# A change to a kernel

A Trainium2 kernel in raw Bass. Each change is traced through the code before it is run; then its result is given, and at the end why.

## The reference

~~~python
import numpy as np
import jax
import jax.numpy as jnp
def _softmax(x, axis=-1):
    return jax.nn.softmax(x, axis=axis)
def _gelu(x):
    return jax.nn.gelu(x, approximate=True)
def _silu(x):
    return jax.nn.silu(x)
def _sigmoid(x):
    return jax.nn.sigmoid(x)
def _layernorm(x, axis=-1, eps=1e-05):
    m = jnp.mean(x, axis=axis, keepdims=True)
    v = jnp.var(x, axis=axis, keepdims=True)
    return (x - m) / jnp.sqrt(v + eps)
def _scatter_add(tgt, idx, src, axis=0):
    return tgt.at[idx].add(src)
def _segment_sum(src, seg, n):
    return jax.ops.segment_sum(src, seg, n)
kernel_name = 'mk_seq_preln_d1_jaxref_r8_da3bb0'
def setup_inputs(seed: int=0):
    np.random.seed(seed)
    _w = jnp.asarray
    def _L0_attn_setup():
        import jax, jax.numpy as jnp
        import numpy as np
        D_MODEL = 128
        NUM_HEADS = 16
        OMEGA_0 = 30.0
        D_K = D_MODEL // NUM_HEADS
        def _siren_uniform(key, shape, fan_in, omega_0=OMEGA_0):
            bound = np.sqrt(6.0 / fan_in) / omega_0
            return jax.random.uniform(key, shape, minval=-bound, maxval=bound, dtype=jnp.float32)
        key = jax.random.key(seed)
        ks = jax.random.split(key, 9)
        B, S = (2, 256)
        x = jax.random.normal(ks[0], (B, S, D_MODEL), dtype=jnp.float32)
        Wq = _siren_uniform(ks[1], (D_MODEL, D_MODEL), D_MODEL)
        bq = _siren_uniform(ks[2], (D_MODEL,), D_MODEL)
        Wk = _siren_uniform(ks[3], (D_MODEL, D_MODEL), D_MODEL)
        bk = _siren_uniform(ks[4], (D_MODEL,), D_MODEL)
        Wv = _siren_uniform(ks[5], (D_MODEL, D_MODEL), D_MODEL)
        bv = _siren_uniform(ks[6], (D_MODEL,), D_MODEL)
        Wo = _siren_uniform(ks[7], (D_MODEL, D_MODEL), D_MODEL)
        bo = _siren_uniform(ks[8], (D_MODEL,), D_MODEL)
        return {'x': x, 'Wq': Wq, 'bq': bq, 'Wk': Wk, 'bk': bk, 'Wv': Wv, 'bv': bv, 'Wo': Wo, 'bo': bo}
    _L0_attn_in = _L0_attn_setup()
    def _L0_ffn_setup():
        import jax, jax.numpy as jnp
        import numpy as np
        B, S, H, I, E_ROUTED, TOP_K = (8, 256, 128, 256, 8, 2)
        def _expert(x, Wg, Wu, Wd):
            return jax.nn.silu(x @ Wg.T) * (x @ Wu.T) @ Wd.T
        key = jax.random.key(seed)
        ks = jax.random.split(key, 9)
        s = 0.02
        return {'x': jax.random.normal(ks[0], (B, S, H), dtype=jnp.float32), 'Wg_s': jax.random.normal(ks[1], (I, H), dtype=jnp.float32) * s, 'Wu_s': jax.random.normal(ks[2], (I, H), dtype=jnp.float32) * s, 'Wd_s': jax.random.normal(ks[3], (H, I), dtype=jnp.float32) * s, 'Wg': jax.random.normal(ks[4], (E_ROUTED, I, H), dtype=jnp.float32) * s, 'Wu': jax.random.normal(ks[5], (E_ROUTED, I, H), dtype=jnp.float32) * s, 'Wd': jax.random.normal(ks[6], (E_ROUTED, H, I), dtype=jnp.float32) * s, 'Wr': jax.random.normal(ks[7], (E_ROUTED, H), dtype=jnp.float32) * s, 'rb': jnp.zeros((E_ROUTED,), dtype=jnp.float32)}
    _L0_ffn_in = _L0_ffn_setup()
    _d = {'L0_attn_x': _L0_attn_in['x'], 'L0_attn_Wq': _L0_attn_in['Wq'], 'L0_attn_bq': _L0_attn_in['bq'], 'L0_attn_Wk': _L0_attn_in['Wk'], 'L0_attn_bk': _L0_attn_in['bk'], 'L0_attn_Wv': _L0_attn_in['Wv'], 'L0_attn_bv': _L0_attn_in['bv'], 'L0_attn_Wo': _L0_attn_in['Wo'], 'L0_attn_bo': _L0_attn_in['bo'], 'L0_ffn_Wg_s': _L0_ffn_in['Wg_s'], 'L0_ffn_Wu_s': _L0_ffn_in['Wu_s'], 'L0_ffn_Wd_s': _L0_ffn_in['Wd_s'], 'L0_ffn_Wg': _L0_ffn_in['Wg'], 'L0_ffn_Wu': _L0_ffn_in['Wu'], 'L0_ffn_Wd': _L0_ffn_in['Wd'], 'L0_ffn_Wr': _L0_ffn_in['Wr'], 'L0_ffn_rb': _L0_ffn_in['rb']}
    _x0 = _d['L0_attn_x']
    _d['L0_attn_x'] = jax.random.normal(jax.random.fold_in(jax.random.key(seed), 1), (8, 512, 128), dtype=_x0.dtype)
    del _x0
    return _d
def reference(L0_attn_x, L0_attn_Wq, L0_attn_bq, L0_attn_Wk, L0_attn_bk, L0_attn_Wv, L0_attn_bv, L0_attn_Wo, L0_attn_bo, L0_ffn_Wg_s, L0_ffn_Wu_s, L0_ffn_Wd_s, L0_ffn_Wg, L0_ffn_Wu, L0_ffn_Wd, L0_ffn_Wr, L0_ffn_rb):
    def _L0_attn_ref(x, Wq, bq, Wk, bk, Wv, bv, Wo, bo):
        import jax, jax.numpy as jnp
        import numpy as np
        D_MODEL = 128
        NUM_HEADS = 16
        OMEGA_0 = 30.0
        D_K = D_MODEL // NUM_HEADS
        def _siren_uniform(key, shape, fan_in, omega_0=OMEGA_0):
            bound = np.sqrt(6.0 / fan_in) / omega_0
            return jax.random.uniform(key, shape, minval=-bound, maxval=bound, dtype=jnp.float32)
        B, S, _ = x.shape
        scale = np.sqrt(D_K).astype(np.float32)
        def proj(W, b):
            y = jnp.einsum('bsd,ed->bse', x, W) + b
            return y.reshape(B, S, NUM_HEADS, D_K).transpose(0, 2, 1, 3)
        Q = proj(Wq, bq)
        K = proj(Wk, bk)
        V = proj(Wv, bv)
        logits = jnp.einsum('bhqd,bhkd->bhqk', Q, K) / scale
        attn = jnp.sin(OMEGA_0 * logits)
        out = jnp.einsum('bhqk,bhkd->bhqd', attn, V)
        out = out.transpose(0, 2, 1, 3).reshape(B, S, D_MODEL)
        return jnp.einsum('bsd,ed->bse', out, Wo) + bo
    def _L0_ffn_ref(x, Wg_s, Wu_s, Wd_s, Wg, Wu, Wd, Wr, rb):
        import jax, jax.numpy as jnp
        import numpy as np
        B, S, H, I, E_ROUTED, TOP_K = (8, 256, 128, 256, 8, 2)
        def _expert(x, Wg, Wu, Wd):
            return jax.nn.silu(x @ Wg.T) * (x @ Wu.T) @ Wd.T
        shared = _expert(x, Wg_s, Wu_s, Wd_s)
        logits = jnp.einsum('bsh,eh->bse', x, Wr) + rb
        probs = jax.nn.sigmoid(logits)
        scores, idx = jax.lax.top_k(probs, TOP_K)
        cw = (jax.nn.one_hot(idx, E_ROUTED, dtype=x.dtype) * scores[..., None]).sum(-2)
        out = shared
        for e in range(E_ROUTED):
            out = out + cw[..., e:e + 1] * _expert(x, Wg[e], Wu[e], Wd[e])
        return out
    x = L0_attn_x
    x = x + _L0_attn_ref(_layernorm(x, axis=-1), L0_attn_Wq, L0_attn_bq, L0_attn_Wk, L0_attn_bk, L0_attn_Wv, L0_attn_bv, L0_attn_Wo, L0_attn_bo)
    x = x + _L0_ffn_ref(_layernorm(x, axis=-1), L0_ffn_Wg_s, L0_ffn_Wu_s, L0_ffn_Wd_s, L0_ffn_Wg, L0_ffn_Wu, L0_ffn_Wd, L0_ffn_Wr, L0_ffn_rb)
    return x
_drawn_inputs = setup_inputs
def setup_inputs(seed=0):
    import zlib
    import numpy as np
    out = dict(_drawn_inputs(seed))
    spreads = {'L0_ffn_rb': (0.0, 0.8)}
    factors = {'L0_attn_Wq': 7.256,
     'L0_attn_bq': 8.0,
     'L0_attn_Wk': 7.384,
     'L0_attn_bk': 8.0,
     'L0_attn_Wv': 7.331,
     'L0_attn_bv': 8.0,
     'L0_attn_Wo': 7.152,
     'L0_attn_bo': 8.0,
     'L0_ffn_Wg_s': 6.649,
     'L0_ffn_Wu_s': 6.455,
     'L0_ffn_Wd_s': 6.399,
     'L0_ffn_Wg': 8.0,
     'L0_ffn_Wu': 8.0,
     'L0_ffn_Wd': 8.0,
     'L0_ffn_Wr': 8.0}
    for name, (base, spread) in spreads.items():
        noise = np.random.default_rng([zlib.crc32(name.encode()), seed]).standard_normal(out[name].shape)
        drawn = base * np.exp(spread * noise) if base else spread * noise
        out[name] = jnp.asarray(drawn.astype(out[name].dtype))
    for name, factor in factors.items():
        out[name] = (out[name] * factor).astype(out[name].dtype)
    return out
~~~

## The kernel

This version passes the check below. Parts that the changes do not touch are left out, as marked.

~~~python
from contextlib import ExitStack
import numpy as np
import concourse.bass as bass
from concourse import mybir
ALU = mybir.AluOpType
ACT = mybir.ActivationFunctionType
AX = mybir.AxisListType
F32 = mybir.dt.float32
F16 = mybir.dt.float16
U32 = mybir.dt.uint32
I32 = mybir.dt.int32
P = 128
ROWS, SEQ, DM = 8, 512, 128
# ... lines 14 to 16 left out
EXP, HID, CH = 9, 256, 2
ROUTED = EXP - 1
# ... lines 19 to 22 left out
KSCALE = 8.0
QSCALE = (GRID / KSCALE) * 30.0 / (np.sqrt(DK) * 2.0 * np.pi)
SIN_SCALE = -float(np.nextafter(np.float32(2.0 * np.pi / GRID), np.float32(0.0)))
PAIRS = HEADS // 2
SUM_ROW, BACK_ROW = 24, 25
def two_halves(hi, lo):
    bits = np.array([lo, hi], np.float16).view(np.float32)
    return float(bits[0])
TWO_MAGIC_Q = two_halves(MAGIC_Q, MAGIC_Q)
TWO_MAGIC_K = two_halves(MAGIC_K, MAGIC_K)
TWO_BACK_K = -two_halves(-MAGIC_K, -MAGIC_K)
XSCALE, WSCALE = 256.0, 64.0
HSCALE = 16.0
# ... lines 36 to 41 stand in the diff
RING = 4
LAG = 4
LAST_SUMS = {0: 14, 2: 15}
TAIL = ROWS * SLOTS
TAIL_SUMS = {0: 14, 1: 15}
S_XT1, S_COPYX1, S_Q, S_SCALEQ, S_K, S_SCALEK, S_V = 1, 2, 3, 4, 8, 9, 11
S_QHI, S_QLO, S_KHI, S_PLACEV, S_KLO, S_KNEG = 5, 6, 10, 13, 16, 17
S_STOREQ, S_LOADQ, S_STOREK, S_LOADK = 7, 12, 18, 23
S_STATS1, S_AGGR1, S_POW1, S_APPLY1, S_ADDBO = 27, 28, 28, 29, 31
S_COPYO, S_OUT, S_RES, S_STATS2, S_AGGR2, S_POW2, S_APPLY2, S_XHI, S_XLO = 3, 6, 7, 8, 9, 9, 11, 14, 15
S_XT2, S_COPYX2, S_ROUTE, S_LOGIT, S_TANH, S_TOP, S_CHOOSE = 16, 17, 19, 20, 20, 21, 22
S_PREFIX, S_DISPATCH, S_SCATTER = 23, 24, 27
E_COPYO, E_OUT, E_RES, E_POW2, E_APPLY2, E_XS = 1, 3, 3, 4, 5, 5
E_XT2, E_COPYX2, E_ROUTE, E_LOGIT, E_TANH, E_TOP = 9, 9, 11, 11, 11, 12
E_TILES = 12
PREP_FIRST, PREP_EVERY = 12, 4
ROUTE_GROUPS = [(0, 1), (2, 3), (4, 5), (6,)]
DENSE = 7
GROUP_OF = {j: g for g, rows in enumerate(ROUTE_GROUPS) for j in rows}
# ... lines 61 to 67 stand in the diff
def scatter_slot(g, k):
    return SLOTS * (ROUTE_GROUPS[g][-1] + 1) + S_SCATTER + k
SCATTERS = [2 * TT * len(rows) for rows in ROUTE_GROUPS]
SHARED, SPARSE, FULL = "shared", "sparse", "full"
def plan():
    shared = [(SLOTS * (j + 1) + S_COPYX2 + 3, (SHARED, j, t, None)) for j in range(ROWS - 1) for t in range(TT)]
    sparse = [(scatter_slot(g, SCATTERS[g]) + 6, (SPARSE, g, i, None)) for g in range(len(ROUTE_GROUPS)) for i in range(GTILES[g])]
    tiles, slots = [], []
    for a in range(SLOTS + 1, TAIL, 2):
        urgent = shared and a >= SLOTS * (shared[0][1][1] + 2) + 24
        queue = shared if urgent else sparse if sparse and sparse[0][0] <= a else shared
        if queue and queue[0][0] <= a:
            tiles.append(queue.pop(0)[1])
# ... lines 81 to 83 left out
    a = TAIL
    while sparse or late or dense:
        ready = sparse and sparse[0][0] <= a
        if late and not (ready and (a - TAIL) % 2):
            tiles.append(late.pop(0))
            slots.append(a)
        elif a >= TAIL + E_TILES and dense and not (ready and (a - TAIL) % 2):
            tiles.append(dense.pop(0))
            slots.append(a)
        elif ready:
            tiles.append(sparse.pop(0)[1])
            slots.append(a)
        a += 1
    return tiles, slots
TILES, GU_SLOT = plan()
NT = len(TILES)
# ... lines 100 to 106 stand in the diff
HID_SLOT = [a + 1 if a < TAIL else a for a in GU_SLOT]
ROUTED_TILES = [i for i, tile in enumerate(TILES) if tile[0] == SPARSE]
RANK = {i: r for r, i in enumerate(ROUTED_TILES)}
D_MAIN = sum(a < TAIL + 2 for a in D_SLOT)
GU_MAIN = sum(a < TAIL + 2 for a in GU_SLOT)
LAST_TILE = {}
for _i, _tile in enumerate(TILES):
    LAST_TILE[_tile[:2]] = _i
END = D_SLOT[-1] + 1
def load_slots():
    sparse, full = [], []
    for r, i in enumerate(ROUTED_TILES):
        a = scatter_slot(TILES[i][1], 0)
        if r >= WR:
            a = max(a, D_SLOT[ROUTED_TILES[r - WR]] + 1)
        sparse.append(max(a, sparse[-1]) if sparse else a)
    for e in range(ROUTED):
        full.append(TAIL - SLOTS // 2 if e < WF else D_SLOT[TILES.index((FULL, DENSE, TT - 1, e - WF))])
    return sparse, full
LOAD_SLOT, FULL_SLOT = load_slots()
def row_slots():
    out = []
    for r, i in enumerate(ROUTED_TILES):
        g = TILES[i][1]
        a = scatter_slot(g, SCATTERS[g]) + 1
        if r >= XT:
            a = max(a, GU_SLOT[ROUTED_TILES[r - XT]] + 1)
# ... lines 134 to 136 left out
Y_SLOT = [D_SLOT[i] + 1 for i in ROUTED_TILES]
LAST_RANK = [RANK[LAST_TILE[SPARSE, g]] for g in range(len(ROUTE_GROUPS))]
def gather_slots():
    taken = {scatter_slot(g, k) for g in range(len(ROUTE_GROUPS)) for k in range(SCATTERS[g])}
    out = []
    for g in range(len(ROUTE_GROUPS)):
        a, mine = Y_SLOT[LAST_RANK[g]] + 2, []
        while len(mine) < SCATTERS[g]:
            if a not in taken:
                mine.append(a)
                taken.add(a)
            a += 1
        out.append(mine)
# ... lines 150 to 160 left out
GU_AT, D_AT, HID_AT = at(GU_SLOT), at(D_SLOT), at(HID_SLOT)
# ... lines 162 to 177 left out
def sine_attention_moe_kernel(nc, x, wq, bq, wk, bk, wv, bv, wo, bo, wgu, wd, wr, rb, ident, out):
    with ExitStack() as ctx:
        def sb(name, shape, dt=F32):
            return ctx.enter_context(nc.sbuf_tensor(name, shape, dt))
        def ps(name, shape):
            return ctx.enter_context(nc.psum_tensor(name, shape, F32))
        def sem(name):
            return ctx.enter_context(nc.semaphore(name))
        def sems(name, n):
            return [sem(f"{name}{i}") for i in range(n)]
        def dram(name, shape, dt):
            return nc.dram_tensor(name, shape, dt, kind="Internal").ap()
# ... lines 190 to 193 left out
        x_all = sb("x_all", [P, ROWS * TT * DM])
        keys = [sb(f"keys{i}", [P, PAIRS, SEQ], F16) for i in range(2)]
        queries = [sb(f"queries{i}", [P, PAIRS, SEQ], F16) for i in range(2)]
# ... lines 197 to 199 left out
        wq_s, wk_s, wv_s, wo_s, id_s = (sb(n, [P, DM]) for n in ("wq_s", "wk_s", "wv_s", "wo_s", "id_s"))
        id16, upper, ones = (sb(n, [P, P], F16) for n in ("id16", "upper", "ones"))
        bv_s, bo_s = sb("bv_s", [P, DM]), sb("bo_s", [P, DM])
        bq_s, bk_s, bqs, bks = (sb(n, [P, 1]) for n in ("bq_s", "bk_s", "bqs", "bks"))
        wr_s, wr64, rb_s = sb("wr_s", [P, ROUTED]), sb("wr64", [P, ROUTED]), sb("rb_s", [P, ROUTED])
        wr_hi, wr_lo = sb("wr_hi", [P, ROUTED], F16), sb("wr_lo", [P, ROUTED], F16)
        stats = [sb(f"stats{i}", [P, TT, 6]) for i in range(2)]
        mv = [sb(f"mv{i}", [P, TT, 2]) for i in range(2)]
        var_eps = [sb(f"var_eps{i}", [P, TT]) for i in range(2)]
        rstd = [sb(f"rstd{i}", [P, TT]) for i in range(2)]
        minus_half = sb("minus_half", [P, TT])
        xn, xs = sb("xn", [P, TT, DM]), sb("xs", [P, TT, DM])
        xn_t = sb("xn_t", [P, SEQ])
        qf, kf = sb("qf", [P, SEQ]), sb("kf", [P, SEQ])
        q_parts, k_parts, k_minus = (sb(n, [P, 2, SEQ], F16) for n in ("q_parts", "k_parts", "k_minus"))
        o_t = sb("o_t", [P, SEQ])
        x_pack = [sb(f"x_pack{i}", [P, TT, 2 * DM], F16) for i in range(4)]
        x2_t = [sb(f"x2_t{i}", [P, 2 * SEQ], F16) for i in range(2)]
        w_shared = sb("w_shared", [P, 2 * WCOLS], F16)
        w_ring = [sb(f"w_ring{i}", [P, 2 * WCOLS], F16) for i in range(WR)]
        w_full = [sb(f"w_full{i}", [P, 2 * WCOLS], F16) for i in range(WF)]
# ... lines 221 to 228 stand in the diff
        zeros = sb("zeros", [P, 2 * DM], F16)
        logit, tanh_z = sb("logit", [P, TT, ROUTED]), sb("tanh_z", [P, TT, ROUTED])
        prob, rest = sb("prob", [P, TT, PAD]), sb("rest", [P, TT, PAD])
        top8, wanted = sb("top8", [P, TT, 8]), sb("wanted", [P, TT, 8])
        mask = [sb(f"mask{i}", [P, MAXN + 1, ROUTED], F16) for i in range(2)]
        weight = [sb(f"weight{i}", [P, MAXN, ROUTED]) for i in range(2)]
        place = [[sb(f"place{i}{c}", [P, MAXN], U32) for c in "ab"] for i in range(len(ROUTE_GROUPS))]
        share = [[sb(f"share{i}{c}", [P, MAXN]) for c in "ab"] for i in range(len(ROUTE_GROUPS))]
        expert = [sb(f"expert{i}", [P, MAXT], I32) for i in range(len(ROUTE_GROUPS))]
        spread, whole = sb("spread", [P, ROUTED]), sb("whole", [P, ROUTED])
        scan = [sb(f"scan{i}", [P, 2 * ROUTED]) for i in range(4)]
        before = sb("before", [P, ROUTED])
        pos, chosen = sb("pos", [P, MAXN, ROUTED]), sb("chosen", [P, MAXN, ROUTED])
        far, both = sb("far", [P, MAXN]), sb("both", [P, MAXN])
        is_far, far_w, near_w = (sb(n, [P, MAXN, ROUTED]) for n in ("is_far", "far_w", "near_w"))
        tile_no, started, passed = sb("tile_no", [P, MAXT]), sb("started", [P, MAXT, ROUTED]), sb("passed", [P, MAXT])
        lane = sb("lane", [P, P])
        q_three, k_three = (dram(n, (P, 3, SEQ), F16) for n in ("q_three", "k_three"))
        q_four, k_four = (dram(n, (P, 4, SEQ), F16) for n in ("q_four", "k_four"))
        w_dram = dram("w_dram", (ROUTED, P, 2 * WCOLS), F16)
        x_sorted = [dram(f"x_sorted{i}", (MAXT * P, 2 * DM), F16) for i in range(2)]
        y_sorted = [dram(f"y_sorted{i}", (MAXT * P, DM), F32) for i in range(2)]
        ld_x0, ld_x1, ld_x, ld_id, ld_qk, ld_wv, ld_small, ld_wo, ld_r = (
            sem(n) for n in ("ld_x0", "ld_x1", "ld_x", "ld_id", "ld_qk", "ld_wv", "ld_small", "ld_wo", "ld_r"))
        zeroed, lanes, consts, table_step = sem("zeroed"), sem("lanes"), sem("consts"), sem("table_step")
        magic_step, magic_rows, bias_ready = sem("magic_step"), sem("magic_rows"), sem("bias_ready")
        staged, w_hi_ready, w_split, w_stored = sems("staged", 2), sem("w_hi_ready"), sem("w_split"), sem("w_stored")
        stats_done, mv_done, var_ready, rstd_ready = (
            sems(n, 2) for n in ("stats_done", "mv_done", "var_ready", "rstd_ready"))
        xn_ready, xs_ready, x_hi_ready, pack_ready = (sem(n) for n in ("xn_ready", "xs_ready", "x_hi_ready", "pack_ready"))
        res_ready = sem("res_ready")
        xt1_done, xt_ready = sem("xt1_done"), sem("xt_ready")
        q_done, k_done, v_done = sem("q_done"), sem("k_done"), sem("v_done")
        qf_ready, kf_ready, v_ready = sem("qf_ready"), sem("kf_ready"), sem("v_ready")
        q_hi_ready, k_hi_ready = sem("q_hi_ready"), sem("k_hi_ready")
        q_split, k_split, k_negated = sem("q_split"), sem("k_split"), sem("k_negated")
        q_stored, k_stored = sem("q_stored"), sem("k_stored")
        q_first, k_first, q_loaded, k_loaded = sem("q_first"), sem("k_first"), sem("q_loaded"), sem("k_loaded")
        scored, sined, summed = sem("scored"), sem("sined"), sem("summed")
        o_ready, y_done, x1_done = sem("o_ready"), sem("y_done"), sem("x1_done")
        xt2_done, x2t_ready = sem("xt2_done"), sem("x2t_ready")
        r_done, logit_ready, tanh_ready = sem("r_done"), sem("logit_ready"), sem("tanh_ready")
        top_step, mask_ready, weight_ready = sem("top_step"), sem("mask_ready"), sem("weight_ready")
        ranked, pos_ready, place_step, places_ready, experts_ready, shares_ready = (
# ... lines 273 to 280 stand in the diff
        def x_tile(b, t):
            return x_all[:, (b * TT + t) * DM:(b * TT + t + 1) * DM]
        block = ctx.enter_context(nc.Block())
        def gu_bank(i):
            return g_banks[i % BANKS] if i >= GU_MAIN else g_ps[:, :]
        def d_bank(i):
            return (d_banks[i % BANKS] if i >= D_MAIN else d_ps[:, :])[:, 0:DM]
        def scattered_by(g):
            return 16 * (GATHERS_BEFORE[g] + SCATTERS[g])
        @block.sync
        def _(sync):
            x_tiles = x.rearrange("b (t p) d -> p b t d", p=P)
            out_rows = out.rearrange("b (t p) d -> p b t d", p=P)
# ... lines 294 to 302 left out
            def store_q(n):
# ... lines 304 to 307 left out
                hi, lo = (q_parts[:, i:i + 1, :] for i in range(2))
                sync.dma_start(q_four[:, 0:2], hi.broadcast_to([P, 2, SEQ])).then_inc(q_stored, 16)
                sync.dma_start(q_four[:, 2:4], lo.broadcast_to([P, 2, SEQ])).then_inc(q_stored, 16)
                sync.dma_start(q_three[:, 0:2], hi.broadcast_to([P, 2, SEQ])).then_inc(q_stored, 16)
                sync.dma_start(q_three[:, 2:3], lo).then_inc(q_stored, 16)
# ... lines 313 to 324 left out
            def stage_weights(e):
                if e >= 2:
                    sync.wait_ge(w_split, e - 1)
                mine = stage[e % 2]
                sync.dma_start(mine[:, 0:2 * HID], wgu[e]).then_inc(staged[e % 2], 16)
                sync.dma_start(mine[:, 2 * HID:].rearrange("p (c n) -> p c n", c=CH),
                               wd[e].rearrange("(c p) n -> p c n", p=P)).then_inc(staged[e % 2], 16)
            def store_weights(e):
                sync.wait_ge(w_split, e + 1)
                sync.dma_start(w_dram[e - 1], w_ring[(e - 1) % WR][:, :]).then_inc(w_stored, 16)
            def load_rows(r):
                _, g, tile, _ = TILES[ROUTED_TILES[r]]
                sync.wait_ge(scattered, scattered_by(g))
                if r >= XT:
                    sync.wait_ge(gu_done, ROUTED_TILES[r - XT] + 1)
                sync.dma_start_transpose(xt[r % XT][:, :, :], x_sorted[g % 2][tile * P:(tile + 1) * P, :]).then_inc(xt_loaded[r % XT], 16)
            def load_weights(r):
# ... lines 342 to 345 left out
                if r >= WR:
                    sync.wait_ge(down_done, ROUTED_TILES[r - WR] + 1)
                e = sync.value_load(expert[g][0:1, tile:tile + 1], min_val=0, max_val=ROUTED - 1)
                sync.dma_start(w_ring[r % WR][:, :], w_dram[bass.ds(e, 1)].rearrange("o p n -> p (o n)")).then_inc(w_loaded[r % WR], 16)
            def load_full(e):
                if e >= WF:
                    sync.wait_ge(down_done, TILES.index((FULL, DENSE, TT - 1, e - WF)) + 1)
                sync.dma_start(w_full[e % WF][:, :], w_dram[e]).then_inc(f_loaded[e % WF], 16)
            def clear(i):
                sync.wait_ge(zeroed, 1)
                sync.dma_start(x_sorted[i].rearrange("(t p) n -> p t n", p=P),
                               zeros[:, :].unsqueeze(1).broadcast_to([P, MAXT, 2 * DM])).then_inc(cleared, 16)
            def store_y(r):
# ... lines 359 to 363 left out
                sync.wait_ge(d_read, i + 1)
# ... lines 365 to 368 left out
            def store_last(t):
                sync.wait_ge(d_read, TILES.index((FULL, DENSE, t, ROUTED - 1)) + 1)
# ... lines 371 to 386 left out
            for a in range(END + 1):
                b, s = divmod(a, SLOTS)
                for r in ROWS_AT.get(a, ()):
                    load_rows(r)
                for r in LOAD_AT.get(a, ()):
                    load_weights(r)
                for e in FULL_AT.get(a, ()):
                    load_full(e)
                for r in Y_AT.get(a, ()):
# ... lines 396 to 429 left out
        def _(pe):
            def xt1(n):
# ... lines 432 to 437 left out
                for t in range(TT):
                    mm = pe.transpose(r_ps[:, t * P:(t + 1) * P], xn[:, t, :], id_s[:, :])
                mm.then_inc(xt1_done, 1)
# ... lines 441 to 449 left out
            def project_v(n, bank):
                if n:
                    pe.wait_ge(kf_ready, n + 1)
                for t in range(TT):
                    mm = pe.matmul(bank[:, t * P:(t + 1) * P], xn_t[:, t * P:(t + 1) * P], wv_s[:, :],
                                   start=True, stop=True)
                mm.then_inc(v_done, 1)
            def scores(b, u):
# ... lines 458 to 470 left out
                for i in range(2):
                    rows = slice(64 * i, 64 * i + 64)
                    mm = pe.matmul(score[h][:, i, :], keys[b % 2][rows, 2 * j + h, kt * P:(kt + 1) * P],
                                   queries[b % 2][rows, 2 * j + h, :], start=True, stop=True)
                mm.then_inc(scored, 1)
            def sum_values(b, k):
# ... lines 477 to 482 left out
                for i in range(PER):
                    h = (j * PER + i) * 32
                    mm = pe.matmul(o_ps[32 * i:32 * i + 32, :], vals[b % 2][:, kt, h:h + 32], attn[k % RING][:, i, :],
                                   start=(k == 0), stop=(k == UNITS - 1))
                mm.then_inc(summed, 1)
            def project_out(j):
# ... lines 489 to 494 left out
                for t in range(TT):
                    mm = pe.matmul(r_ps[:, t * P:(t + 1) * P], o_t[:, t * P:(t + 1) * P], wo_s[:, :],
                                   start=True, stop=True)
                mm.then_inc(y_done, 1)
            def xt2(j):
# ... lines 500 to 502 left out
                turned_rows = r_ps[:, :].bitcast(F16)
                for half in range(2):
                    for t in range(TT):
                        mm = pe.transpose(turned_rows[:, half * SEQ + t * P:half * SEQ + (t + 1) * P],
                                          x_pack[j % 4][:, t, half * DM:(half + 1) * DM], id16[:, :])
                mm.then_inc(xt2_done, 1)
            def route(j):
                pe.wait_ge(x2t_ready, j + 1)
                x_t = x2_t[j % 2]
                for t in range(TT):
                    here = r_ps[:, t * ROUTED:(t + 1) * ROUTED]
                    hi, lo = (x_t[:, half * SEQ + t * P:half * SEQ + (t + 1) * P] for half in range(2))
                    pe.matmul(here, hi, wr_hi[:, :], start=True, stop=False)
                    pe.matmul(here, hi, wr_lo[:, :], start=False, stop=False)
                    pe.matmul(here, lo, wr_hi[:, :], start=False, stop=False)
                    mm = pe.matmul(here, lo, wr_lo[:, :], start=False, stop=True)
                mm.then_inc(r_done, 1)
            def ranks(g):
# ... lines 521 to 527 left out
                for t in range(t0, MAXN):
                    later = MAXN - t
                    mm = pe.matmul(r_ps[:, (t + 1) * ROUTED:(MAXN + 1) * ROUTED].rearrange("p (t e) -> p t e", e=ROUTED), ones[:, :],
                                   picked[:, t:t + 1, :].broadcast_to([P, later, ROUTED]),
                                   start=False, stop=(later == 1), skip_group_check=True)
                mm.then_inc(ranked, 1)
            def gate_up(i):
                kind, row, t, e = TILES[i]
                if kind == SPARSE:
                    r = RANK[i]
                    pe.wait_ge(xt_loaded[r % XT], 16 * (r // XT + 1))
                    pe.wait_ge(w_loaded[r % WR], 16 * (r // WR + 1))
                    w = w_ring[r % WR]
                    hi, lo = xt[r % XT][:, 0, :], xt[r % XT][:, 1, :]
                else:
                    pe.wait_ge(x2t_ready, row + 1)
                    if kind == FULL:
                        pe.wait_ge(f_loaded[e % WF], 16 * (e // WF + 1))
                        w = w_full[e % WF]
                    else:
                        pe.wait_ge(w_split, 1)
                        w = w_shared
                    hi, lo = (x2_t[row % 2][:, half * SEQ + t * P:half * SEQ + (t + 1) * P] for half in range(2))
                if i >= GU_MAIN + BANKS - 1:
                    pe.wait_ge(hid_ready, i - BANKS + 1)
                elif i:
                    pe.wait_ge(hid_ready, min(i, GU_MAIN))
# ... lines 555 to 561 stand in the diff
                mm.then_inc(gu_done, 1)
            def down(i):
                kind, row, t, e = TILES[i]
                if kind == SPARSE:
# ... lines 566 to 584 stand in the diff
            pe.wait_ge(ld_qk, 64)
            pe.wait_ge(xt_ready, 1)
            project_k(0, score[0][:, 0, :])
            project_q(0, score[0][:, 1, :])
            pe.wait_ge(ld_wv, 16)
            project_v(0, score[1][:, 0, :])
            pe.wait_ge(ld_wo, 16)
            pe.wait_ge(consts, 3)
            for a in range(END + 1):
                b, s = divmod(a, SLOTS)
                tail = a - TAIL
                if b < ROWS:
                    scores(b, s)
# ... lines 598 to 603 left out
                for i in D_AT.get(a, ()):
                    down(i)
                for i in GU_AT.get(a, ()):
# ... lines 607 to 632 left out
        def _(act):
# ... lines 634 to 660 left out
            def copy_x2(j):
                act.wait_ge(xt2_done, j + 1)
                act.activation(x2_t[j % 2][:, :], r_ps[:, :].bitcast(F16), ACT.Copy).then_inc(x2t_ready, 1)
# ... lines 664 to 666 left out
            def silu(i):
                act.wait_ge(gu_done, i + 1)
                if i >= 2:
                    act.wait_ge(hid_ready, i - 1)
                act.activation(gate[i % 2][:, :], gu_bank(i)[:, 0:HID], ACT.Silu, scale=UNSCALE).then_inc(gate_ready, 1)
# ... lines 672 to 684 left out
            def store_first_q():
                act.wait_ge(q_split, 1)
                hi, lo = (q_parts[:, i:i + 1, :] for i in range(2))
                act.dma_start(q_four[:, 0:2], hi.broadcast_to([P, 2, SEQ])).then_inc(q_stored, 16)
                act.dma_start(q_four[:, 2:4], lo.broadcast_to([P, 2, SEQ])).then_inc(q_stored, 16)
                act.dma_start(q_three[:, 0:2], hi.broadcast_to([P, 2, SEQ])).then_inc(q_stored, 16)
                act.dma_start(q_three[:, 2:3], lo).then_inc(q_stored, 16)
# ... lines 692 to 702 left out
            for a in range(END + 1):
                b, s = divmod(a, SLOTS)
                tail = a - TAIL
                if b < ROWS:
                    sine(b, s)
                for i in HID_AT.get(a, ()):
# ... lines 709 to 730 left out
        def _(dve):
# ... lines 732 to 735 left out
            def norm_aggr(n, which):
# ... lines 737 to 743 left out
                else:
                    dve.tensor_scalar(var_eps[1][:, :], mv[1][:, :, 1], EPS, 1.0 / XSCALE ** 2, ALU.add, ALU.mult).then_inc(var_ready[1], 1)
            def norm_first(n, tiles):
# ... lines 747 to 749 left out
                for t in tiles:
                    ins = dve.tensor_scalar(xn[:, t, :], x_tile(n, t), mv[0][:, t, 0:1], rstd[0][:, t:t + 1], ALU.subtract, ALU.mult)
                ins.then_inc(xn_ready, 1)
            def norm_second(n, tiles):
                dve.wait_ge(rstd_ready[1], n + 1)
                for t in tiles:
                    ins = dve.tensor_scalar(xs[:, t, :], x_tile(n, t), mv[1][:, t, 0:1], rstd[1][:, t:t + 1], ALU.subtract, ALU.mult)
# ... lines 757 to 771 left out
            def q_lo(n):
                dve.wait_ge(q_hi_ready, n + 1)
                dve.tensor_tensor(q_parts[:, 1, :], qf[:, :], q_parts[:, 0, :], ALU.subtract).then_inc(q_split, 1)
# ... lines 775 to 777 left out
                    dve.wait_ge(k_stored, 64 * n)
                dve.tensor_copy(k_parts[:, 0, :], kf[:, :]).then_inc(k_hi_ready, 1)
            def k_lo(n):
                dve.wait_ge(k_hi_ready, n + 1)
                dve.tensor_tensor(k_parts[:, 1, :], kf[:, :], k_parts[:, 0, :], ALU.subtract).then_inc(k_split, 1)
            def k_neg(n):
                dve.wait_ge(k_split, n + 1)
                dve.tensor_scalar(k_minus[:, :, :], k_parts[:, :, :], -1.0, None, ALU.mult).then_inc(k_negated, 1)
            def magic_queries(par):
                dve.memset(queries[par][:, :, :].rearrange("p h t -> p (h t)").bitcast(F32), TWO_MAGIC_Q).then_inc(magic_rows, 1)
            def magic_keys(par):
                dve.tensor_copy(keys[par][:, :, :].rearrange("p h t -> p (h t)").bitcast(F32),
                                magic[:, 0:1].broadcast_to([P, PAIRS * SEQ // 2])).then_inc(magic_rows, 1)
# ... lines 791 to 797 stand in the diff
                dve.wait_ge(res_ready, j + 1)
                dve.tensor_tensor(x_row(j), r_ps[:, :], x_row(j), ALU.add).then_inc(x1_done, 1)
                dve.wait_ge(x1_done, j + 1)
            def pack_hi(j):
                dve.wait_ge(xs_ready, 2 * j + 2)
                if j >= 4:
                    dve.wait_ge(scattered, scattered_by(GROUP_OF[j - 4]))
                    dve.wait_ge(xt2_done, j - 3)
                dve.tensor_copy(x_pack[j % 4][:, :, 0:DM], xs[:, :, :]).then_inc(x_hi_ready, 1)
            def pack_lo(j):
                dve.wait_ge(x_hi_ready, j + 1)
                mine = x_pack[j % 4]
                dve.tensor_tensor(mine[:, :, DM:2 * DM], xs[:, :, :], mine[:, :, 0:DM], ALU.subtract).then_inc(pack_ready, 1)
            def logits(j):
                dve.wait_ge(r_done, j + 1)
                bias = rb_s[:, :].unsqueeze(1).broadcast_to([P, TT, ROUTED])
                dve.scalar_tensor_tensor(out=logit[:, :, :], in0=r_ps[:, 0:TT * ROUTED].rearrange("p (t e) -> p t e", t=TT),
                                         scalar=UNSCALE, in1=bias, op0=ALU.mult, op1=ALU.add).then_inc(logit_ready, 1)
            def top_two(j):
                step = 4 * j
                dve.wait_ge(tanh_ready, j + 1)
                dve.tensor_scalar(prob[:, :, 0:ROUTED], tanh_z[:, :, :], 0.5 * DOWN_UNSCALE, 0.5 * DOWN_UNSCALE, ALU.mult, ALU.add).then_inc(top_step, 1)
# ... lines 820 to 825 left out
            def choose(j):
                g = GROUP_OF.get(j, len(ROUTE_GROUPS))
# ... lines 828 to 836 left out
                dve.scalar_tensor_tensor(out=weight[g % 2][:, t0:t0 + TT, :], in0=rest[:, :, 0:ROUTED], scalar=-1.5,
                                         in1=prob[:, :, 0:ROUTED], op0=ALU.is_lt, op1=ALU.mult).then_inc(weight_ready, 1)
            def settle(g, k):
                dve.wait_ge(place_step, 13 * g + k)
            def parts(g):
# ... lines 842 to 844 left out
                dve.tensor_scalar(spread[:, :], r_ps[:, MAXN * ROUTED:(MAXN + 1) * ROUTED], 63.5, 1.0 / P, ALU.add, ALU.mult).then_inc(place_step, 1)
# ... lines 846 to 848 left out
                dve.tensor_scalar(scan[0][:, ROUTED:], whole[:, :], TO_WHOLE, None, ALU.subtract).then_inc(place_step, 1)
# ... lines 850 to 853 left out
                dve.tensor_tensor(before[:, :], scan[3][:, ROUTED:], scan[0][:, ROUTED:], ALU.subtract).then_inc(place_step, 1)
                settle(g, 7)
                dve.scalar_tensor_tensor(out=pos[:, tiles, :], in0=before[:, :].unsqueeze(1).broadcast_to([P, n, ROUTED]), scalar=float(P),
                                         in1=r_ps[:, t0 * ROUTED:MAXN * ROUTED].rearrange("p (t e) -> p t e", e=ROUTED),
                                         op0=ALU.mult, op1=ALU.add).then_inc(pos_ready, 1)
            def places(g):
                tiles = slice(token_tile(g, ROUTE_GROUPS[g][0], 0), MAXN)
                dve.wait_ge(pos_ready, g + 1)
                dve.scalar_tensor_tensor(out=chosen[:, tiles, :], in0=pos[:, tiles, :], scalar=1.0, in1=mask[g % 2][:, tiles, :],
                                         op0=ALU.add, op1=ALU.mult).then_inc(place_step, 1)
# ... lines 864 to 867 left out
                dve.scalar_tensor_tensor(out=place[g][0][:, tiles], in0=both[:, tiles], scalar=-1.0, in1=far[:, tiles],
                                         op0=ALU.add, op1=ALU.subtract)
# ... lines 870 to 878 left out
            def shares(g):
                t0 = token_tile(g, ROUTE_GROUPS[g][0], 0)
                tiles, n = slice(t0, MAXN), MAXN - t0
                w = weight[g % 2][:, tiles, :]
                dve.tensor_tensor(is_far[:, tiles, :], chosen[:, tiles, :], far[:, tiles].unsqueeze(2).broadcast_to([P, n, ROUTED]), ALU.is_equal).then_inc(place_step, 1)
                settle(g, 12)
                dve.tensor_tensor(far_w[:, tiles, :], is_far[:, tiles, :], w, ALU.mult).then_inc(place_step, 1)
                settle(g, 13)
                dve.tensor_tensor(near_w[:, tiles, :], w, far_w[:, tiles, :], ALU.subtract).then_inc(shares_ready, 1)
                dve.tensor_reduce(share[g][1][:, tiles], far_w[:, tiles, :], AX.X, ALU.add)
                dve.wait_ge(shares_ready, 2 * g + 1)
                dve.tensor_reduce(share[g][0][:, tiles], near_w[:, tiles, :], AX.X, ALU.add).then_inc(shares_ready, 1)
# ... lines 891 to 903 stand in the diff
                here = d_bank(i)
                if kind == SPARSE:
                    r = RANK[i]
                    if r >= 3:
                        dve.wait_ge(y_stored[r % 3], 16 * (r // 3))
                    dve.tensor_copy(y_sb[r % 3][:, :], here).then_inc(d_read, 1)
                    return
                if kind == FULL:
                    dve.wait_ge(weight_ready, ROWS)
                    dve.wait_ge(d_read, TILES.index((FULL, row, t, e - 1) if e else (SHARED, row, t, None)) + 1)
                    scale = weight[len(ROUTE_GROUPS) % 2][:, t, e:e + 1]
                else:
                    dve.wait_ge(x1_done, row + 1)
                    scale = DOWN_UNSCALE
                dve.scalar_tensor_tensor(out=x_tile(row, t), in0=here, scalar=scale, in1=x_tile(row, t), op0=ALU.mult, op1=ALU.add).then_inc(d_read, 1)
            def combine(g, row, c):
                j = ROUTE_GROUPS[g][row]
                if c == 0:
                    dve.wait_ge(gathered[row], 16 * 2 * TT * (g + 1))
                    dve.wait_ge(d_read, LAST_TILE[SHARED, j] + 1)
# ... lines 924 to 926 left out
                for t in range(TT):
                    tile = token_tile(g, j, t)
                    ins = dve.scalar_tensor_tensor(out=x_tile(j, t), in0=y_back[:, row * 2 * TT + 2 * t + c, :], scalar=share[g][c][:, tile:tile + 1],
                                                   in1=x_tile(j, t), op0=ALU.mult, op1=ALU.add)
# ... lines 931 to 939 left out
            dve.tensor_scalar(magic_back[:, :], magic_back[:, :], TWO_BACK_K, None, ALU.mult).then_inc(magic_step, 1)
# ... lines 941 to 943 left out
            dve.scalar_tensor_tensor(out=magic[:, :], in0=magic_sum[:, :], scalar=TWO_MAGIC_K, in1=magic_back[:, :],
                                     op0=ALU.mult, op1=ALU.subtract).then_inc(magic_step, 1)
# ... lines 946 to 963 left out
            for a in range(END + 1):
                b, s = divmod(a, SLOTS)
                tail = a - TAIL
                for i in D_AT.get(a, ()):
                    read_down(i)
                for i in HID_AT.get(a, ()):
# ... lines 970 to 1040 left out
                for g, row in combines_at(a - 1):
                    combine(g, row, 1)
        @block.gpsimd
        def _(pool):
            def inv_sqrt(n, which):
                pool.wait_ge(var_ready[which], n + 1)
                pool.tensor_tensor(rstd[which][:, :], var_eps[which][:, :], minus_half[:, :], ALU.pow).then_inc(rstd_ready[which], 1)
            def add_bo(n):
                pool.wait_ge(xn_ready, 2 * n + 2)
                row = x_row(n).rearrange("p (t d) -> p t d", t=TT)
                pool.tensor_tensor(row, row, bo_s[:, :].unsqueeze(1).broadcast_to([P, TT, DM]), ALU.add).then_inc(res_ready, 1)
            def weights_hi(e):
                pool.wait_ge(staged[e % 2], 32 * (e // 2 + 1))
# ... lines 1054 to 1063 stand in the diff
                if (row, t, c) == (0, 0, 0):
                    pool.wait_ge(places_ready, g + 1)
                    pool.wait_ge(cleared, 32)
                pool.indirect_dma_start(out=x_sorted[g % 2], out_offset=bass.IndirectOffsetOnAxis(ap=place[g][c][:, tile:tile + 1], axis=0),
                                        in_=x_pack[j % 4][:, t, :], in_offset=None).then_inc(scattered, 16)
            def gather(g, row, t, c):
                j = ROUTE_GROUPS[g][row]
                tile = token_tile(g, j, t)
                if (row, t, c) == (0, 0, 0):
                    for i in range(3):
                        pool.wait_ge(y_stored[i], 16 * len(range(i, LAST_RANK[g] + 1, 3)))
                    if g:
# ... lines 1076 to 1095 left out
            pool.wait_ge(lanes, 1)
            pool.tensor_scalar(upper[:, :], lane[:, :], 0.0, 1.0, ALU.is_gt, ALU.mult)
            pool.wait_ge(ld_id, 16)
            pool.tensor_scalar(id16[:, :], id_s[:, :], 1.0, 1.0, ALU.mult, ALU.mult).then_inc(consts, 1)
            pool.wait_ge(ld_r, 16)
            pool.tensor_scalar(wr64[:, :], wr_s[:, :], WSCALE, 1.0, ALU.mult, ALU.mult).then_inc(table_step, 1)
            pool.wait_ge(table_step, 1)
            pool.tensor_scalar(wr_hi[:, :], wr64[:, :], 1.0, 1.0, ALU.mult, ALU.mult).then_inc(table_step, 1)
            pool.wait_ge(table_step, 2)
            pool.tensor_tensor(wr_lo[:, :], wr64[:, :], wr_hi[:, :], ALU.subtract).then_inc(consts, 1)
            pool.wait_ge(ld_small, 48)
            add_bo(0)
# ... lines 1108 to 1115 stand in the diff
                    inv_sqrt(ROWS - 1, 1)
                if b + 2 < ROWS:
                    if s == S_POW1:
                        inv_sqrt(b + 2, 0)
                    if s == S_ADDBO:
                        add_bo(b + 2)
                e = prep_at(a)
                if e is not None:
                    weights_hi(e)
                for which in scatters_at(a):
                    scatter(*which)
                for which in gathers_at(a):
                    gather(*which)
def kernel(L0_attn_x, L0_attn_Wq, L0_attn_bq, L0_attn_Wk, L0_attn_bk, L0_attn_Wv, L0_attn_bv, L0_attn_Wo, L0_attn_bo,
# ... lines 1130 to 1132 left out
    order = np.arange(DM).reshape(PER, GROUPS, DK).transpose(1, 0, 2).reshape(-1)
# ... lines 1134 to 1136 left out
    arrays = {
        "x": np.asarray(L0_attn_x),
        "wq": np.asarray(L0_attn_Wq)[order].T, "bq": np.asarray(L0_attn_bq)[order].reshape(DM, 1),
        "wk": np.asarray(L0_attn_Wk)[order].T, "bk": np.asarray(L0_attn_bk)[order].reshape(DM, 1),
# ... lines 1141 to 1149 left out
    out = nc.dram_tensor("out", (ROWS, SEQ, DM), F32, kind="ExternalOutput").ap()
    sine_attention_moe_kernel(nc, *args, out)
    return _run(nc, [arrays], core_ids=[0]).results[0]["out"]
~~~

## The check

Each version is built for the chip and then run in the instruction-level simulator with its race detector on. The run must end, and the outputs must be finite and agree with the reference within bounds. A version can fail by a data race, a semaphore race, a deadlock, NaN or inf, wrong values, a read of memory that it has not written, or a refusal by the build. The simulator fills memory that was never written with NaN and refuses most reads of bytes that still belong to an earlier tile. The race detector takes semaphore waits and drains, with what follows from them, as order. Queue order serves between TensorE's matmuls and transposes, except in the row-tile case below; on another engine it does not order a compute instruction's write after an earlier compute instruction's read, whatever the distance. It also counts as data races, when nothing orders them, two engines on one PSUM bank and 32-partition quadrant, reads included; two matmuls from different row tiles of one tiling mode into one bank and quadrant; and two Pool instructions in which different Q7 cores both read or both write the same 16 partitions, the cores being counted from each operand's start partition. A wait on an engine's compute instruction covers its earlier compute instructions. Most reads of SBUF or PSUM bytes last written under another tensor's name are refused, padding included.

## Change 1, to the kernel above

~~~diff
--- before.py
+++ after.py
@@ -36,6 +36,7 @@
 UNSCALE = 1.0 / (XSCALE * WSCALE)
 DOWN_UNSCALE = 1.0 / (HSCALE * WSCALE)
 WCOLS = 2 * HID + CH * DM
+GUCOLS = 2 * HID
 TO_WHOLE = 1.5 * 2.0 ** 23
 SLOTS = 2 * GROUPS * TT
 UNITS = SLOTS // 2
@@ -61,7 +62,7 @@
 GTILES = [2 * TT * len(rows) + ROUTED - 1 for rows in ROUTE_GROUPS]
 MAXT = max(GTILES)
 MAXN = TT * max(len(rows) for rows in ROUTE_GROUPS)
-WR, WF, XT, HR, HB = 6, 2, 5, 5, 6
+WR, WF, XT, HR = 6, 2, 5, 6
 BANKS = 3
 def token_tile(g, j, t):
     return MAXN - TT * len(ROUTE_GROUPS[g]) + TT * ROUTE_GROUPS[g].index(j) + t
@@ -100,7 +101,7 @@
 def down_slots():
     out = []
     for a in GU_SLOT:
-        a = a + 6 if a < TAIL - 2 else a + 4
+        a = a + 4 if a < TAIL - 2 else a + 3
         out.append(max(a, out[-1]) if out else a)
     return out
 D_SLOT = down_slots()
@@ -221,8 +222,6 @@
         xt = [sb(f"xt{i}", [P, 2, P], F16) for i in range(XT)]
         gate = [sb(f"gate{i}", [P, HID]) for i in range(2)]
         hid = [sb(f"hid{i}", [P, HID]) for i in range(HR)]
-        hid_hi = [sb(f"hid_hi{i}", [P, HID], F16) for i in range(HB)]
-        hid_lo = [sb(f"hid_lo{i}", [P, HID], F16) for i in range(HB)]
         y_sb = [sb(f"y_sb{i}", [P, DM]) for i in range(3)]
         y_back = sb("y_back", [P, MAXN * 2, DM])
         stage = [y_back[:, :, :].rearrange("p t n -> p (t n)")[:, i * WCOLS:(i + 1) * WCOLS] for i in range(2)]
@@ -273,8 +272,8 @@
             sem(n) for n in ("ranked", "pos_ready", "place_step", "places_ready", "experts_ready", "shares_ready"))
         cleared, scattered, gathered = sem("cleared"), sem("scattered"), sems("gathered", 2)
         xt_loaded, w_loaded, f_loaded, y_stored = sems("xt_loaded", XT), sems("w_loaded", WR), sems("f_loaded", WF), sems("y_stored", 3)
-        gu_done, gate_ready, hid_ready, hid_hi_ready, hid_lo_ready, down_done, d_read = (
-            sem(n) for n in ("gu_done", "gate_ready", "hid_ready", "hid_hi_ready", "hid_lo_ready", "down_done", "d_read"))
+        gu_done, gate_ready, hid_ready, down_done, d_read = (
+            sem(n) for n in ("gu_done", "gate_ready", "hid_ready", "down_done", "d_read"))
         half_summed, combined, out_stored = sem("half_summed"), sem("combined"), sem("out_stored")
         def x_row(b):
             return x_all[:, b * TT * DM:(b + 1) * TT * DM]
@@ -555,7 +554,7 @@
                 bank = gu_bank(i)
                 for c in range(2 * CH):
                     here = bank[:, c * P:(c + 1) * P]
-                    w_hi, w_lo = w[:, c * P:(c + 1) * P], w[:, WCOLS + c * P:WCOLS + (c + 1) * P]
+                    w_hi, w_lo = w[:, c * P:(c + 1) * P], w[:, GUCOLS + c * P:GUCOLS + (c + 1) * P]
                     pe.matmul(here, w_hi, hi, start=True, stop=False)
                     pe.matmul(here, w_hi, lo, start=False, stop=False)
                     mm = pe.matmul(here, w_lo, hi, start=False, stop=True)
@@ -566,19 +565,15 @@
                     w = w_ring[RANK[i] % WR]
                 else:
                     w = w_full[e % WF] if kind == FULL else w_shared
-                pe.wait_ge(hid_lo_ready, i + 1)
+                pe.wait_ge(hid_ready, i + 1)
                 if i >= D_MAIN + BANKS - 1:
                     pe.wait_ge(d_read, i - BANKS + 1)
                 elif i:
                     pe.wait_ge(d_read, min(i, D_MAIN))
                 here = d_bank(i)
+                w_down = w[:, 2 * GUCOLS:].bitcast(F32)
                 for c in range(CH):
-                    hi, lo = (half[i % HB][:, c * P:(c + 1) * P] for half in (hid_hi, hid_lo))
-                    col = 2 * HID + c * DM
-                    w_hi, w_lo = w[:, col:col + DM], w[:, WCOLS + col:WCOLS + col + DM]
-                    pe.matmul(here, hi, w_hi, start=(c == 0), stop=False)
-                    pe.matmul(here, hi, w_lo, start=False, stop=False)
-                    mm = pe.matmul(here, lo, w_hi, start=False, stop=(c == CH - 1))
+                    mm = pe.matmul(here, hid[i % HR][:, c * P:(c + 1) * P], w_down[:, c * DM:(c + 1) * DM], start=(c == 0), stop=(c == CH - 1))
                 mm.then_inc(down_done, 1)
             pe.wait_ge(ld_id, 16)
             xt1(0)
@@ -791,7 +786,8 @@
             def split_weights(e):
                 dve.wait_ge(w_hi_ready, e + 1)
                 mine = w_ring[(e - 1) % WR] if e else w_shared
-                dve.scalar_tensor_tensor(out=mine[:, WCOLS:], in0=stage[e % 2], scalar=WSCALE, in1=mine[:, 0:WCOLS],
+                dve.tensor_scalar(mine[:, 2 * GUCOLS:].bitcast(F32), stage[e % 2][:, GUCOLS:], WSCALE, None, ALU.mult)
+                dve.scalar_tensor_tensor(out=mine[:, GUCOLS:2 * GUCOLS], in0=stage[e % 2][:, 0:GUCOLS], scalar=WSCALE, in1=mine[:, 0:GUCOLS],
                                          op0=ALU.mult, op1=ALU.subtract).then_inc(w_split, 1)
             def residual(j):
                 dve.wait_ge(y_done, j + 1)
@@ -891,13 +887,9 @@
             def hidden(i):
                 dve.wait_ge(gate_ready, i + 1)
                 if i >= HR:
-                    dve.wait_ge(hid_lo_ready, i - HR + 1)
+                    dve.wait_ge(down_done, i - HR + 1)
                 dve.scalar_tensor_tensor(out=hid[i % HR][:, :], in0=gu_bank(i)[:, HID:2 * HID], scalar=UNSCALE * HSCALE, in1=gate[i % 2][:, :],
                                          op0=ALU.mult, op1=ALU.mult).then_inc(hid_ready, 1)
-                dve.wait_ge(hid_ready, i + 1)
-                if i >= HB:
-                    dve.wait_ge(down_done, i - HB + 1)
-                dve.tensor_copy(hid_hi[i % HB][:, :], hid[i % HR][:, :]).then_inc(hid_hi_ready, 1)
             def read_down(i):
                 kind, row, t, e = TILES[i]
                 dve.wait_ge(down_done, i + 1)
@@ -1054,10 +1046,7 @@
                 if e - 1 >= WR:
                     pool.wait_ge(w_stored, 16 * (e - 1))
                 mine = w_ring[(e - 1) % WR] if e else w_shared
-                pool.tensor_scalar(mine[:, 0:WCOLS], stage[e % 2], WSCALE, 1.0, ALU.mult, ALU.mult).then_inc(w_hi_ready, 1)
-            def hidden_lo(i):
-                pool.wait_ge(hid_hi_ready, i + 1)
-                pool.tensor_tensor(hid_lo[i % HB][:, :], hid[i % HR][:, :], hid_hi[i % HB][:, :], ALU.subtract).then_inc(hid_lo_ready, 1)
+                pool.tensor_scalar(mine[:, 0:GUCOLS], stage[e % 2][:, 0:GUCOLS], WSCALE, 1.0, ALU.mult, ALU.mult).then_inc(w_hi_ready, 1)
             def scatter(g, row, t, c):
                 j = ROUTE_GROUPS[g][row]
                 tile = token_tile(g, j, t)
@@ -1108,8 +1097,6 @@
             add_bo(1)
             for a in range(END + 1):
                 b, s = divmod(a, SLOTS)
-                for i in HID_AT.get(a, ()):
-                    hidden_lo(i)
                 if 1 <= b < ROWS and s == S_POW2:
                     inv_sqrt(b - 1, 1)
                 if a - TAIL == E_POW2:
~~~

### Trace

1. The diff, hunk by hunk.
- `GUCOLS = 2 * HID` is new (512).
- `HB` goes, and `HR` grows from 5 to 6.
- `down_slots` lags drop from 6/4 to 4/3, which moves `D_SLOT`, `D_MAIN`, `END` and the load, store and gather slots.
- `hid_hi`, `hid_lo` and their two semaphores go.
- `gate_up` takes `w_lo` at `GUCOLS`.
- `down` waits on `hid_ready` and does one fp32 matmul per chunk.
- `split_weights` gains a `tensor_scalar` into `mine[:, 2 * GUCOLS:].bitcast(F32)`, and the low half narrows.
- `hidden` waits on `down_done` and loses its fp16 copy.
- Pool's `weights_hi` narrows, and `hidden_lo` and its loop go.

2. Layout of a weight tile. `WCOLS` = 512 + 256 = 768, so a row has 1536 fp16, 3072 bytes. High gate/up takes 0:512 and low takes 512:1024. The fp32 part takes 1024:1536, which is 256 words starting at byte 2048 and so 4-byte aligned. `stage[:, GUCOLS:]` is 768 − 512 = 256 fp32 columns, the `CH` × `DM` down weights. Shapes match. `w_down[:, c * DM:(c + 1) * DM]` covers 0:128 and 128:256. `gate_up` reads low chunks at 512 + 128c, up to 1024. All 1536 columns are written before `store_weights` copies the row, under the tensor's own name.

3. Is the unmarked `tensor_scalar` covered for its readers? It precedes, on VectorE, the operation carrying `.then_inc(w_split, 1)`, and by the check's rule a wait on that covers it. `store_weights(e)` waits for `e + 1`, and the shared path waits `w_split` at 1. The two VectorE writes are disjoint (1024:1536 and 512:1024), and Pool writes 0:512. Restaging waits `w_split` at `e - 1`, so for e = 2 the value 1 covers tile 0's reads by VectorE and, through `w_hi_ready`, Pool's. For e = 7, Pool waits `w_stored` at 96, after six stores, and VectorE inherits that through `w_hi_ready`. Nothing is left unordered here.

4. Can fp32 bits survive travel as fp16? `w_dram`, `w_ring` and `w_full` are all fp16 and their DMAs have equal dtypes, so no cast occurs. Some low halves will look like fp16 NaN patterns, but every arithmetic read of that region uses `bitcast(F32)`. The printed lines show no arithmetic on those halves as fp16. Whether the simulator inspects a plain copy for NaN patterns is not stated, so a small risk remains.

5. The new matmul. `hid` is fp32 `[P, 128]` with hidden units on partitions, `w_down` is fp32 `[P, 128]`, and the output is tokens by `DM`. Both operands are fp32, like the kernel's `o_t` with `wo_s`. The output is 512 bytes in one bank. The flags are start at c = 0 and stop at c = 1, so one group clears and then accumulates, as the Trainium skill's PSUM page requires. Scale is 16 × 64, matching `DOWN_UNSCALE`. The omitted low-by-low product is now included, so precision does not drop.

6. The `hid` ring. `down(i)` waits `hid_ready` at i + 1, which is `hidden(i)`'s own increment. `hidden(6)` waits `down_done` at 1, so `down(0)` has finished reading slot 0. `hidden(7)` waits 2. The last trip has the same distance of six. `gate[i % 2]` is still guarded by `hid_ready` at i − 1 in `silu`. The removed VectorE waits guarded the removed copy and, through `hid_hi_ready`, Pool's removed `hidden_lo`.

7. Could the six-deep ring deadlock? `SLOTS` = 32 (`UNITS` = 16, since `LAST_SUMS` ends at 15) and `TAIL` = 256. In the main part gate/up slots are at least 2 apart: `hidden(i)` is at a + 1, while `down(i - 6)` is no later than a − 12 + 4 = a − 8. In the tail they are at least 1 apart: `down(i - 6)` is by a − 3. The first tile, at slot 33 or later, has hidden one slot on and down four on. VectorE's `hidden` needs only gate/up and `silu` from the slot before or the same slot. No cycle forms.

8. The main/tail bank switch. A gate/up at 253 gives down at 257, below 258, so `d_ps`. One at 255 gives 258, so `d_banks`; formerly it was 259. Is a score bank free at 258? `TAIL_SUMS` puts the last value sums at tail 0 and 1, whose attention input is the sine output, so TensorE is past the last sine reads by slot 257. The bank definitions and those wait lines are left out. Gate/up already switches at the same `TAIL + 2`. For i = `D_MAIN` or `D_MAIN + 1` the wait is `d_read` at `D_MAIN`, which frees `d_ps`. For i = `D_MAIN + 2` it is again `D_MAIN`, and for `D_MAIN + 3` it is `D_MAIN + 1`, the read of the bank's previous tile.

9. Orders lost with `hidden_lo`. Pool used to wait on every hidden tile. Does `scatter` for g = 2, which overwrites `x_sorted[0]`, still follow group 0's transposing loads? It waits `places_ready` at 3, from VectorE. Scatter 2 begins at 32 × 6 + 27 = 219. Group 0 has 23 tiles from slot 91 + 16 + 6 = 113, two slots each with some shared tiles between, so it ends at 165. VectorE has then run those `hidden` calls, each behind `gate_ready`, `gu_done` and `xt_loaded`. For g = 3 at 251, group 1 starts at 177 and ends at 229, so the chain holds there too.

10. Does Pool still order the first gather, which overwrites `y_back`, after the staging reads? It waits `y_stored`, which follows `d_read`. VectorE issued those reads after all `split_weights`, whose slots are 13 to 45. The new stage read lies under the same chain. `inv_sqrt` and `add_bo` keep `var_ready` and `xn_ready`, and VectorE's earlier reads of `rstd` precede the next row's `var_ready`.

11. Moved slots. Tail down slots move one earlier uniformly, and `END` with them. Main ones move two earlier, so group 1's gathers begin at 236 rather than 238 and skip the taken slots 251 to 258. Weight loads wait `down_done`, full loads wait their own tile, and `read_down` waits `down_done`. Shared tiles of rows 2 and 3 become urgent at 184 or later, well before group 1's combine. `END` still covers the last combine. For full weights, e − 2's last down lies about four tiles before e's first gate/up, against a lag of three.

12. Space shrinks: twelve 512-byte buffers leave and one 1 KiB buffer enters.

13. Weighing. No certain fault was found. The riskiest new access is the fp32 down-weight write inside an fp16 tile, closed by the later `.then_inc(w_split, 1)`. Next is Pool's lost order for `x_sorted` reuse, closed by `places_ready` behind `gate_ready`. The residual doubt is the unprinted bank waits at slot 258 and a possible NaN check on copied bits. The forecast is a pass.

Verdict before the run: it passes the check (chance of passing: 84 in 100).

### Result

The version produced NaN or inf.

~~~text
NonfiniteError: w_ring0 has 995 nan elements, 0.5060831705729167%
~~~

## Trying a fix

Step 4 named this risk. The 995 NaNs in `w_ring0` are 0.506% of its 128 × 1536 fp16 elements, near the 1024 expected from 32768 low halves. `store_weights` copies fp32 words as fp16. The ring and full copies need fp32 views on both sides, without a cast.

~~~diff
--- before.py
+++ after.py
@@ -245,5 +245,5 @@
         q_three, k_three = (dram(n, (P, 3, SEQ), F16) for n in ("q_three", "k_three"))
         q_four, k_four = (dram(n, (P, 4, SEQ), F16) for n in ("q_four", "k_four"))
-        w_dram = dram("w_dram", (ROUTED, P, 2 * WCOLS), F16)
+        w_dram = dram("w_dram", (ROUTED, P, WCOLS), F32)
         x_sorted = [dram(f"x_sorted{i}", (MAXT * P, 2 * DM), F16) for i in range(2)]
         y_sorted = [dram(f"y_sorted{i}", (MAXT * P, DM), F32) for i in range(2)]
@@ -331,5 +331,5 @@
             def store_weights(e):
                 sync.wait_ge(w_split, e + 1)
-                sync.dma_start(w_dram[e - 1], w_ring[(e - 1) % WR][:, :]).then_inc(w_stored, 16)
+                sync.dma_start(w_dram[e - 1], w_ring[(e - 1) % WR][:, :].bitcast(F32)).then_inc(w_stored, 16)
             def load_rows(r):
                 _, g, tile, _ = TILES[ROUTED_TILES[r]]
@@ -346,9 +346,9 @@
                     sync.wait_ge(down_done, ROUTED_TILES[r - WR] + 1)
                 e = sync.value_load(expert[g][0:1, tile:tile + 1], min_val=0, max_val=ROUTED - 1)
-                sync.dma_start(w_ring[r % WR][:, :], w_dram[bass.ds(e, 1)].rearrange("o p n -> p (o n)")).then_inc(w_loaded[r % WR], 16)
+                sync.dma_start(w_ring[r % WR][:, :].bitcast(F32), w_dram[bass.ds(e, 1)].rearrange("o p n -> p (o n)")).then_inc(w_loaded[r % WR], 16)
             def load_full(e):
                 if e >= WF:
                     sync.wait_ge(down_done, TILES.index((FULL, DENSE, TT - 1, e - WF)) + 1)
-                sync.dma_start(w_full[e % WF][:, :], w_dram[e]).then_inc(f_loaded[e % WF], 16)
+                sync.dma_start(w_full[e % WF][:, :].bitcast(F32), w_dram[e]).then_inc(f_loaded[e % WF], 16)
             def clear(i):
                 sync.wait_ge(zeroed, 1)
~~~

All three weight DMAs now move 768 fp32 words per partition. The down weights are finite there, and a finite fp16 in a word's upper half cannot give fp32's all-ones exponent, so the packed gate/up pairs are finite too. Bytes, waits and counts stay the same. The remaining risks are a check by the tensor's own dtype, and a race or slot fault later in the run that this stop hid. A pass is likely. Chance of passing: 85 in 100.

The patched version passed the check.

The run confirms that fp32 views on these copies satisfy the check, though the tiles stay declared fp16; it was not on a chip. The copied bytes are the same, so only the check is quieted, and nothing of the change is given up. "All three weight DMAs" is too wide: `stage_weights` issues more; the three are the copies through `w_dram`. The load hunks were not tested alone.

## Why change 1 failed

The message's element count and the passing run, in which the same bytes are copied through other views, bear out the cause: the simulator judges finiteness by the dtype of the accessed view, even in a plain copy. Before the change every half in these tiles was a finite fp16 value. A chip would be unharmed: the DMA has equal dtypes, and the Trainium skill's DMA page calls a cast a transfer whose source and destination dtypes differ.

The trace in hindsight. Step 4 reached the place and left it. It said "Some low halves will look like fp16 NaN patterns" and then called what followed "a small risk", without estimating how many or naming the instruction that reads them. The stated check lists NaN or inf as a way to fail. With 32768 low halves per tile and odds of about 1 in 32, a NaN pattern is practically certain on the first store. Only the checker's treatment of a copy was open, so that single question deserved most of the weight.

Step 13 kept the doubt, as "a possible NaN check on copied bits", but again gave it too little weight. What it says of `w_split` holds for order; that semaphore does not settle how the bits are typed. The counts in steps 2, 3 and 12 hold on recount. Step 11 has a harmless slip: by `a >= SLOTS * (shared[0][1][1] + 2) + 24`, row 2 becomes urgent at 152 and only row 3 at 184, so "184 or later" is wrong for row 2.

To carry over. When a change packs fp32 words into an fp16 tensor through `bitcast`, list every access that still views those bytes as fp16, DMA copies included, and estimate how many halves read as NaN. Viewing finite fp16 pairs as fp32 does not have that problem.
